# A change to a kernel

A Trainium2 kernel in raw Bass. Each change is traced through the code before it is run; then its result is given, and at the end why.

## The inputs

From the reference program:

~~~python
kernel_name = 'mk_prb_d2_jaxref_r8_a083d4'
~~~

The reference program's inputs, by name, type and shape:

~~~text
L0_attn_hidden_states: float32 [8, 256, 512]
L0_attn_Wqkv: float32 [512, 544]
L0_attn_Wo: float32 [512, 512]
L0_ffn_A: float32 [4, 16, 512]
L0_ffn_B: float32 [4, 512, 16]
L0_ffn_Wr: float32 [4, 512]
L1_attn_Wq: float32 [512, 16, 32]
L1_attn_bq: float32 [16, 32]
L1_attn_Wk: float32 [512, 16, 1]
L1_attn_bk: float32 [16, 1]
L1_attn_Wv: float32 [512, 16, 1]
L1_attn_bv: float32 [16, 1]
L1_ffn_gate_wq: int32 [1792, 512]
L1_ffn_gate_scale: float32 [1792]
L1_ffn_up_wq: int32 [1792, 512]
L1_ffn_up_scale: float32 [1792]
L1_ffn_down_wq: int32 [512, 1792]
L1_ffn_down_scale: float32 [512]
~~~

## The kernel

This version passes the check below. Parts that the changes do not touch are left out, as marked.

~~~python
import math
from contextlib import ExitStack
import numpy as np
import concourse.bass as bass
from concourse import mybir
P = 128
BATCH, SEQ, HID = 8, 256, 512
NH, HD = 32, 16
CHUNK = 512
NCH = BATCH * SEQ // CHUNK
NT = CHUNK // P
NK = HID // P
NB = CHUNK // SEQ
HG = 4
NHG = NH // HG
NE, LR = 4, 16
INTER = 1792
NI = INTER // P
EPS = 1e-5
SCALE = HD ** -0.5
LORA_SCALE = 16.0 / math.sqrt(16.0)
PART_Q = [0, 0, 1, 0, 2, 1]
PART_K = [0, 1, 0, 2, 0, 1]
R_ALIBI = 6 * HD
R_MAX = R_ALIBI + 6
ROWS = R_MAX + 3
TOKC = 2 * HD + NE + NE * LR
C_V, C_L, C_M = HD, 2 * HD, 2 * HD + NE
C1 = 3 * HD
VC = 3 * HD + 1
XS = 256.0
HS = 2.0 ** -17
TR = 4
NJ = SEQ // TR
JT = P // TR
XSLOTS = 6
PSLOTS = 6
ESLOTS = 3
F32, BF16, F16, I32 = mybir.dt.float32, mybir.dt.bfloat16, mybir.dt.float16, mybir.dt.int32
ALU = mybir.AluOpType
ACT = mybir.ActivationFunctionType
AX = mybir.AxisListType
def max_groups():
    out, j = [], 0
    while j < NJ:
        n = 8
        while j + n > NJ or n * TR * (j + n) > 512:
            n -= 1
        out.append((j, n))
        j += n
    return out
N_FFN = 2 * NK + 4
MAXG = max_groups()
NMG = len(MAXG)
LAST = 2 * NCH - 1
ENGINES = ("PE", "ACT", "DVE", "POOL", "SP")
POOL_OF = {"xT0": "A", "tok": "A", "kT": "A", "q": "A", "pv": "A", "attT": "A", "out": "A",
           "xT1": "B", "tok1": "B", "gate": "B", "up": "B", "half": "B", "max": "B", "exp": "E"}
BANKS_OF = {"A": 2, "B": 4, "E": 2}
FREED_BY = {"xT0": "ACT", "kT": "ACT", "attT": "ACT", "exp": "ACT"}
US = {"PE": {"xT0": 0.95, "tok": 2.4, "kT": 0.25, "q": 3.5, "pv": 0.65, "attT": 0.5, "out": 4.6, "xT1": 0.65, "tok1": 1.0,
             "gate": 1.75, "up": 1.75, "half": 3.05, "down": 3.05},
      "ACT": {"start": 3.4, "store": 0.5, "xT0": 0.6, "q": 0.6, "kT": 0.6, "mix": 0.3, "exp": 1.05, "attT": 0.55, "xT1": 0.6,
              "att2": 1.0, "gate": 0.65, "up": 0.65},
      "DVE": {"tables": 1.8, "ln0": 0.85, "xn0": 0.7, "tok": 2.6, "q": 0.75, "mix": 2.4, "mixb": 1.7, "setup0": 1.2, "setup1": 3.2,
              "setup2": 2.5, "setup3": 2.0, "max": 0.55, "nm": 1.7, "exp": 0.86, "pv": 1.1, "out": 0.7, "ln1": 0.85, "xn1": 0.6,
              "xT1": 0.65, "tok1": 0.8, "att1": 4.1, "att2": 1.2, "att3": 3.1, "att4": 2.0, "gate": 0.7, "up": 0.7, "down": 1.4},
      "POOL": {"start": 2.0, "ffn_load": 1.2, "ln0": 1.0, "ln1": 1.0, "setup1": 3.0, "q": 2.7, "exp": 1.17, "att4": 4.2, "up": 1.17},
      "SP": {"x_load": 2.6, "consts": 4.5, "tables": 4.0, "q": 0.7, "gather": 9.0, "gather_first": 4.8, "late_loads": 8.0,
             "nm": 2.0, "x1_load": 0.6, "down": 0.7}}
RANK = {"PE": {"kT": 0, "exp": 1, "pv": 2, "attT": 3, "xT0": 4, "max": 5, "tok": 6, "xT1": 6, "out": 6, "tok1": 7, "q": 7, "down": 8,
               "half": 9, "up": 10, "gate": 11},
        "ACT": {"start": 0, "store": 1, "gate": 1, "kT": 1, "xT0": 2, "attT": 2, "xT1": 2, "mix": 2, "q": 3, "up": 3, "att2": 3,
                "exp": 4},
        "DVE": {"up": 1, "gate": 1, "nm": 1, "exp": 2, "xT1": 2, "tok": 2, "pv": 3, "out": 3, "q": 3, "ln1": 4, "xn1": 4, "tok1": 4,
                "down": 4, "max": 5, "att1": 5, "att2": 5, "att3": 5, "att4": 5, "mix": 6, "mixb": 6, "xn0": 7, "ln0": 7,
                "tables": 8, "setup0": 8, "setup1": 8, "setup2": 8, "setup3": 8},
        "POOL": {"start": 0, "ln0": 1, "ln1": 1, "exp": 2, "up": 2, "q": 3, "att4": 4, "setup1": 5, "ffn_load": 6},
        "SP": {"x_load": 0, "consts": 1, "nm": 1, "q": 1, "tables": 2, "gather_first": 2, "gather": 2, "down": 3, "x1_load": 3, "late_loads": 4}}
def cost(engine, step):
    if engine == "PE" and step[0] == "exp":
        return 0.25 if step[3] == 1 else 0.48
    if engine == "PE" and step[0] == "max":
        j0, count = MAXG[step[2]]
        return 0.06 + count * max(0.11, TR * (j0 + count) / 2400 + 0.015)
    if step == ("gather", 0):
        return US[engine]["gather_first"]
    return US[engine][step[0]]
class Plan:
    def __init__(self):
        self.starts, self.queues = {}, {e: {} for e in ENGINES}
    def add(self, engine, step, *after, at=0.0):
        self.starts[engine, step] = (after, at)
        self.queues[engine].setdefault(step[0], []).append(step)
    def ready(self, engine, step, end, banks):
        after, at = self.starts[engine, step]
        for e, s, gap in after:
            if (e, s) not in end:
                return math.inf
            at = max(at, end[e, s] + gap)
        if engine == "PE" and step[0] in POOL_OF:
            kind = POOL_OF[step[0]]
            if len(banks[kind]) >= BANKS_OF[kind]:
                s = banks[kind][-BANKS_OF[kind]]
                key = (FREED_BY.get(s[0], "DVE"), ("down",) + s[1:] if s[0] == "half" else s)
                if key not in end:
                    return math.inf
                at = max(at, end[key] + 0.1)
        return at
    def run(self):
        end, free, banks = {}, dict.fromkeys(ENGINES, 0.0), {k: [] for k in BANKS_OF}
        orders = {e: [] for e in ENGINES}
        queues = {e: {n: list(q) for n, q in names.items()} for e, names in self.queues.items()}
        while any(queues.values()):
            best = None
            for e in ENGINES:
                heads = [(max(self.ready(e, q[0], end, banks), free[e]), q[0]) for q in queues[e].values()]
                if not heads or min(heads)[0] == math.inf:
                    continue
                t = min(heads)[0]
                step = min((RANK[e][s[0]], s[1:], s) for at, s in heads if at <= t)[2]
                if best is None or t < best[0]:
                    best = (t, e, step)
            assert best, {e: [q[0] for q in names.values()] for e, names in queues.items()}
            t, e, step = best
            queues[e][step[0]].pop(0)
            if not queues[e][step[0]]:
                del queues[e][step[0]]
            end[e, step] = free[e] = t + cost(e, step) * (1.1 if e == "PE" and 40 < t < 100 else 1.0)
            orders[e].append((t, step))
            if e == "PE" and step[0] in POOL_OF:
                banks[POOL_OF[step[0]]].append(step)
        return orders
def pe(*step, gap=0.3):
    return "PE", step, gap
def act(*step, gap=0.2):
    return "ACT", step, gap
def dve(*step, gap=0.15):
    return "DVE", step, gap
def pool(*step, gap=0.2):
    return "POOL", step, gap
def sp(*step, gap=2.5):
    return "SP", step, gap
def lows(i, g, w):
    return [dve("exp", i, g, 2)] if w == 2 else [pool("exp", i, g, w)]
def attention(p, i):
    c, b = i // 2, i % 2
    for n in range(NMG):
        first = [sp("gather", i, gap=3.5), act("kT", c)] + ([sp("tables")] if i == 0 else [])
        p.add("PE", ("max", i, n), *(first if n == 0 else []))
        p.add("DVE", ("max", i, n), pe("max", i, n), *([dve("nm", i - 2)] if i > 1 else []))
    p.add("DVE", ("nm", i), dve("max", i, NMG - 1))
    p.add("SP", ("nm", i), dve("nm", i))
    for g in range(NHG):
        for w in range(3):
            u = 3 * (i * NHG + g) + w
            p.add("PE", ("exp", i, g, w), *([sp("nm", i, gap=2.8)] if g == w == 0 else []))
            after = [pe("exp", i, g, w)]
            if u >= ESLOTS:
                v = u - ESLOTS
                after += lows(v // (3 * NHG), v // 3 % NHG, v % 3)
            if u >= PSLOTS:
                v = (u - PSLOTS) // 3
                after += [pe("pv", v // NHG, v % NHG)]
            p.add("ACT", ("exp", i, g, w), *after)
            p.add("DVE" if w == 2 else "POOL", ("exp", i, g, w), act("exp", i, g, w))
        p.add("PE", ("pv", i, g), *[a for w in range(3) for a in lows(i, g, w)], *([pe("attT", i - 1, 1, gap=0.0)] if i and g == 0 else []))
        p.add("DVE", ("pv", i, g), pe("pv", i, g), *([pe("attT", i - 1, 0), pe("attT", i - 1, 1)] if i and g == 0 else []))
    for k in range(3):
        p.add("PE", ("attT", i, k), dve("pv", i, NHG - 1) if k < 2 else dve("mixb", c), *([pe("out", i - 1, 1, gap=0.0)] if i else []))
        p.add("ACT", ("attT", i, k), pe("attT", i, k), *([pe("out", i - 1, 1)] if i else []))
    for t in (0, 1):
        p.add("PE", ("out", i, t), sp("x1_load", c, 2 * b + t, gap=0.0), act("attT", i, 0), act("attT", i, 1), act("attT", i, 2), sp("late_loads", gap=6.0))
        p.add("DVE", ("out", i, t), pe("out", i, t), sp("x1_load", c, 2 * b + t))
        p.add("DVE", ("ln1", c, 2 * b + t), dve("out", i, t))
        p.add("POOL", ("ln1", c, 2 * b + t), dve("ln1", c, 2 * b + t))
def query(p, c):
    p.add("SP", ("x_load", c), *([pe("q", c - 1, NK - 1)] if c > 1 else []))
    if c == 0:
        p.add("SP", ("consts",))
    for t in range(NT):
        p.add("DVE", ("ln0", c, t), sp("x_load", c, gap=1.0 + 1.5 * t if c == 0 else 2.5))
        p.add("POOL", ("ln0", c, t), dve("ln0", c, t))
        p.add("DVE", ("xn0", c, t), pool("ln0", c, t), *([pe("q", 0, NK - 1)] if c == 1 else []))
        p.add("PE", ("xT0", c, t), dve("xn0", c, t))
        p.add("ACT", ("xT0", c, t), pe("xT0", c, t))
    for w in (0, 1):
        old = [pe("kT", c - 1), dve("mixb", c - 1)] if c else []
        p.add("PE", ("tok", c, w), act("xT0", c, 2 * w), act("xT0", c, 2 * w + 1), *([pe("pv", 2 * c - 3, NHG - 1)] if c > 1 else []),
              *old, at=0 if c else 10.0)
        p.add("DVE", ("tok", c, w), pe("tok", c, w), *old)
    p.add("PE", ("kT", c), dve("tok", c, 1), *([pe("exp", 2 * c - 3, NHG - 1, 2)] if c > 1 else []))
    p.add("ACT", ("kT", c), pe("kT", c))
    for m in range(NK):
        n = c * NK + m
        p.add("PE", ("q", c, m), *[act("xT0", c, t) for t in range(NT)], *([pe("max", 2 * c - 3, 0)] if c > 1 else []),
              *([pe("tok", c, 1, gap=0.0)] if m == NK - 1 else []), at=0 if c else 12.0)
        old = []
        if n >= 2:
            c2, m2 = (n - 2) // NK, (n - 2) % NK
            old = [("ACT", ("store", m2), 2.5) if c2 == 0 and m2 > 1 else sp("q", c2, m2)]
        p.add("ACT", ("q", c, m), pe("q", c, m), *old)
        p.add("DVE", ("q", c, m), act("q", c, m), *([pool("q", (n - 1) // NK, (n - 1) % NK)] if n else []))
        p.add("POOL", ("q", c, m), dve("q", c, m))
# ... lines 205 to 217 left out
def feed_forward(p, c):
    for t in range(NT):
# ... lines 220 to 222 left out
        p.add("DVE", ("xn1", c, t), pool("ln1", c, t), *([pe("up", c - 1, NI - 1)] if c else [dve("setup3")]))
        p.add("PE", ("xT1", c, t), dve("xn1", c, t))
        p.add("ACT", ("xT1", c, t), pe("xT1", c, t))
        p.add("DVE", ("xT1", c, t), act("xT1", c, t))
    for w in (0, 1):
        p.add("PE", ("tok1", c, w), dve("xT1", c, 2 * w), dve("xT1", c, 2 * w + 1))
        p.add("DVE", ("tok1", c, w), pe("tok1", c, w))
    p.add("DVE", ("att1", c), dve("tok1", c, 1), *([dve("down", c - 1, NT - 1)] if c else []))
    p.add("DVE", ("att2", c), dve("att1", c))
    p.add("ACT", ("att2", c), dve("att2", c))
# ... lines 233 to 235 left out
    for i in range(NI):
        p.add("PE", ("gate", c, i), *([dve("xT1", c, t) for t in range(NT)] + ([pe("down", c - 1, NT - 1)] if c else
                                                                               [pool("ffn_load", N_FFN - 1, gap=10.0)]) if i == 0 else []))
        p.add("PE", ("up", c, i), pe("gate", c, i, gap=0.0))
        p.add("ACT", ("gate", c, i), pe("gate", c, i), *([dve("gate", c, i - 2)] if i > 1 else [dve("setup3")]))
        p.add("DVE", ("gate", c, i), act("gate", c, i), *([pool("up", c, i - 2)] if i > 1 else [dve("down", c - 1, NT - 1)] if c else []))
        p.add("DVE", ("up", c, i), pe("up", c, i), dve("gate", c, i), *([dve("att4", c)] if i == NI - 5 else []))
        p.add("ACT", ("up", c, i), dve("up", c, i))
        p.add("POOL", ("up", c, i), act("up", c, i))
    for t in range(NT):
        p.add("PE", ("half", c, t), pool("up", c, NI // 2 - 1), *([pe("up", c, NI - 1, gap=0.0)] if t == 0 else [pe("down", c, t - 1, gap=0.0)]))
        p.add("PE", ("down", c, t), pe("half", c, t, gap=0.0), pool("up", c, NI - 1))
        p.add("DVE", ("down", c, t), pe("down", c, t), pool("att4", c))
        p.add("SP", ("down", c, t), dve("down", c, t))
# ... lines 250 to 271 left out
ORDER = plan()
STEPS = [step for _, step in ORDER["PE"]]
def order_of(engine):
    return [step for _, step in ORDER[engine]]
USE = {}
for _kind in BANKS_OF:
    for _n, _s in enumerate([s for s in STEPS if POOL_OF.get(s[0]) == _kind]):
        USE[_s] = (_kind, _n)
def build(nc, x, wqkv, wo, lora_a, lora_b, wr, wq1, bq1, wk1, bk1, wv1, bv1,
          gate_w, gate_s, up_w, up_s, down_w, down_s, q_rows, k_cols, mask, ident_f, ident_b, tri, out):
    with ExitStack() as ctx:
        def sb(name, shape, dt):
            return ctx.enter_context(nc.sbuf_tensor(name, shape, dt))
        def sem(name):
            return ctx.enter_context(nc.semaphore(name))
        def bank(name):
            return ctx.enter_context(nc.psum_tensor(name, [P, 512], F32))
# ... lines 289 to 310 left out
        xa = sb("xa", [P, NT, HID], F32)
# ... lines 312 to 335 left out
        lm = sb("lm", [P, NT, NE + NE * LR], F32)
        gate = sb("gate", [P, NT, NE], F32)
        gsum = sb("gsum", [P, NT], F32)
        gmx = sb("gmx", [P, NT], F32)
# ... lines 340 to 354 left out
        S = hbuf[:, 1, NI - 4:NI, :].rearrange("p i n -> p (i n)").bitcast(F32)\
# ... lines 356 to 368 left out
        BANKS = {k: [bank(f"{k}_bank{n}") for n in range(BANKS_OF[k])] for k in BANKS_OF}
# ... lines 370 to 379 left out
        FULL = {k: [sem(f"{k}_bank{n}_full") for n in range(BANKS_OF[k])] for k in BANKS_OF}
        FREE = {k: [sem(f"{k}_bank{n}_used") for n in range(BANKS_OF[k])] for k in BANKS_OF}
# ... lines 382 to 398 left out
        def at_least(eng, s, v):
            if v > 0:
                eng.wait_ge(s, v)
        def turn(*step):
            kind, n = USE[step]
            return kind, n % BANKS_OF[kind], n // BANKS_OF[kind]
        def psum(*step):
            kind, bank_, _ = turn(*step)
            return BANKS[kind][bank_]
        def full(*step):
            kind, bank_, _ = turn(*step)
            return FULL[kind][bank_]
        def free(*step):
            kind, bank_, _ = turn(*step)
            return FREE[kind][bank_]
        def wait_full(eng, *step):
            kind, bank_, n = turn(*step)
            eng.wait_ge(FULL[kind][bank_], n + 1)
        def wait_free(eng, *step):
            kind, bank_, n = turn(*step)
            at_least(eng, FREE[kind][bank_], n)
        def wait_used(eng, *step):
            kind, bank_, n = turn(*step)
            eng.wait_ge(FREE[kind][bank_], n + 1)
        def run(engine, steps):
            for name, *args in order_of(engine):
                if name in steps:
                    steps[name](*args)
        def x_in(c, t):
            return x1[:, t, :] if c == 1 else xa[:, t, :]
        x_v = x.rearrange("(c t p) h -> c p t h", p=P, t=NT)
        out_v = out.rearrange("(c t p) h -> c p t h", p=P, t=NT)
        q_dram = nc.dram_tensor("q_parts", [2, NH * HD, 3, NB, SEQ], BF16).ap()
# ... lines 432 to 440 left out
        N_GATHER = len(PART_Q)
        def store_tile(eng, c, m):
            eng.wait_ge(s_qp, c * NK + m + 1)
            eng.dma_start(q_dram[c % 2, m * P:(m + 1) * P, :, :, :],
                          qs[:, m % 2, :, :].rearrange("p a (b t) -> p a b t", b=NB)).then_inc(s_qd[m], 16)
        def gather_heads(eng, i, tiles, parts, g0):
            c, b = i // 2, i % 2
            for m in tiles:
                eng.wait_ge(s_qd[m], 16 * (c + 1))
            h0, h1 = 8 * tiles[0], 8 * (tiles[-1] + 1)
            for g, part in enumerate(parts, g0):
                eng.dma_start(qq[HD * g:HD * g + HD, b, h0:h1, :],
                              q_dram[c % 2, h0 * HD:h1 * HD, part, b, :].rearrange("(h d) t -> d h t", d=HD))\
                   .then_inc(s_gather[b], 16)
        @block.sync
        def _(sp):
            def x_load(c):
                if c > 1:
                    wait_full(sp, "q", c - 1, NK - 1)
                for t in range(NT):
                    sp.dma_start(x_in(c, t), x_v[c][:, t, :]).then_inc(s_xb[t] if c == 1 else s_x[t], 16)
                    if c == 0 and t == 0:
                        sp.dma_start(identf[:, :], ident_f).then_inc(s_id, 16)
            def consts():
                sp.dma_start(kc[:, :, R_ALIBI:ROWS], k_cols).then_inc(s_const, 16)
                sp.dma_start(identb[:, :], ident_b).then_inc(s_const, 16)
                sp.dma_start(maskb[:, :], mask).then_inc(s_const, 16)
                sp.dma_start(pos_nat, q_rows[3:6, :, 0:SEQ].rearrange("a h t -> (a h) t")).then_inc(s_posin, 16)
                for b in range(NB):
                    sp.dma_start(qq[R_ALIBI:R_ALIBI + 3, b, :, :], q_rows[0:3, :, 0:SEQ]).then_inc(s_qrow, 16)
            def tables():
                sp.wait_ge(s_pos, 1)
                for b in range(NB):
                    for a in range(3):
                        sp.dma_start(qq[R_ALIBI + 3 + a:R_ALIBI + 4 + a, b, :, :],
                                     pos_perm[a * NH:(a + 1) * NH, :]).then_inc(s_posq, 16)
            def q(c, m):
                if c or m < 2:
                    store_tile(sp, c, m)
            def gather_first():
                gather_heads(sp, 0, (0, 1), PART_Q, 0)
            def gather(i):
                c, b = i // 2, i % 2
                if i == 0:
                    gather_heads(sp, 0, (2, 3), PART_Q, 0)
                    return
                if c:
                    wait_full(sp, "exp", i - 2, NHG - 1, 2)
                gather_heads(sp, i, (0, 1, 2, 3), PART_Q, 0)
            def late_loads():
                sp.dma_start(wo_sb[:, 0:NK, :], wo.rearrange(kp, p=P)).then_inc(s_wo, 16)
                sp.dma_start(wo_sb[0:NE * LR, NK, :], lora_b).then_inc(s_wo, 16)
                for dst, src in layer1_small:
                    sp.dma_start(dst, src).then_inc(s_w1, 16)
            def nm(i):
                b = i % 2
                sp.wait_ge(s_nmp, i + 1)
                for part in range(3):
                    sp.dma_start(qq[R_MAX + part:R_MAX + part + 1, b, :, :].rearrange("o h (r j) -> o (h r) j", r=TR),
                                 nmp[:, b, part, :]).then_inc(s_nmrow[b], 16)
            def x1_load(c, t):
                T = NT * c + t
                if c == 0:
                    sp.wait_ge(s_xn0, NT + t + 1)
                at_least(sp, s_out[T % XSLOTS], 16 * (T // XSLOTS))
                sp.dma_start(x1[:, T % XSLOTS, :], x_v[c][:, t, :]).then_inc(s_x1[T % XSLOTS], 16)
            def down(c, t):
                T = NT * c + t
                sp.wait_ge(s_y, T + 1)
                sp.dma_start(out_v[c][:, t, :], x1[:, T % XSLOTS, :]).then_inc(s_out[T % XSLOTS], 16)
# ... lines 511 to 515 left out
        def _(pool):
            def start():
                pool.memset(mhalf[:, :], -0.5).then_inc(s_init, 1)
                pool.memset(vv[:, :, :, 3 * HD:VC], 1.0).then_inc(s_init, 1)
                pool.wait_ge(s_init, 2)
                pool.memset(wo_sb[NE * LR:P, NK, :], 0.0).then_inc(s_init, 1)
                pool.wait_ge(s_init, 3)
                pool.memset(attnT[NE * LR:P, NK, :], 0.0).then_inc(s_init, 1)
                pool.wait_ge(s_init, 4)
            def ffn_load(n):
                k = n // 2
                if n < 2 * NK:
                    pool.dma_start(wgu[:, n % 2, k, :], (gate_w, up_w)[n % 2][k * P:(k + 1) * P, :]).then_inc(s_ffn, 16)
                else:
                    cols = slice((n - 2 * NK) * INTER, (n - 2 * NK + 1) * INTER)
                    pool.dma_start(wd[:, :, :].rearrange("p i n -> p (i n)")[:, cols], down_w[:, cols]).then_inc(s_ffn, 16)
            def rstd(n, t, s_var, mv, rs, s_eps, s_rs):
                pool.wait_ge(s_var, n + 1)
                pool.tensor_scalar(rs[:, t:t + 1], mv[:, t, 1:2], EPS, None, ALU.add).then_inc(s_eps, 1)
                pool.wait_ge(s_eps, n + 1)
                pool.tensor_tensor(rs[:, t:t + 1], rs[:, t:t + 1], mhalf[:, t:t + 1], ALU.pow).then_inc(s_rs, 1)
            def ln0(c, t):
                rstd(NT * c + t, t, s_var0, mv0, rs0, s_eps0, s_rs0)
            def ln1(c, t):
                rstd(NT * c + t, t, s_var1, mv1, rs1, s_eps1, s_rs1)
            def setup1():
                pool.wait_ge(s_cmax, 1)
                pool.partition_all_reduce(cmax[:, 1:2], cmax[:, 0:1], P, bass.bass_isa.ReduceOp.max).then_inc(s_call, 1)
            def q(c, m):
                wait_used(pool, "q", c, m)
                pool.tensor_scalar(qs[:, m % 2, 1, :], rq[:, :], 1.0, None, ALU.mult).then_inc(s_qm, 1)
                pool.wait_ge(s_qm, c * NK + m + 1)
                pool.tensor_tensor(qs[:, m % 2, 2, :], rq[:, :], qs[:, m % 2, 1, :], ALU.subtract).then_inc(s_qp, 1)
            def exp(i, g, w):
                u = 3 * (i * NHG + g) + w
                if w < 2:
                    wait_used(pool, "exp", i, g, w)
                    pool.tensor_tensor(probs[:, u % PSLOTS, 1, :], e32[:, w, :], probs[:, u % PSLOTS, 0, :],
                                       ALU.subtract).then_inc(s_lo01, 1)
            def att4(c):
                pool.wait_ge(s_o1, c + 1)
                for t in range(NT):
                    x1v = x1[:, (NT * c + t) % XSLOTS, :].rearrange("p (d h) -> p d h", h=NH)
                    pool.tensor_tensor(x1v, x1v, o1[:, t, :].unsqueeze(2).broadcast_to([P, HD, NH]),
                                       ALU.add).then_inc(s_x1o, 1)
            def up(c, i):
                pool.wait_ge(s_hh, c * NI + i + 1)
                pool.tensor_tensor(hbuf[:, 1, i, :], hf[:, i % 2, :], hbuf[:, 0, i, :], ALU.subtract).then_inc(s_hl, 1)
            run("POOL", {"start": start, "ffn_load": ffn_load, "ln0": ln0, "ln1": ln1, "setup1": setup1, "q": q, "exp": exp,
                         "att4": att4, "up": up})
        @block.scalar
        def _(act):
            def start():
                act.dma_start(wtok[:, :, 0:C_L], wqkv[:, HID:HID + 2 * HD].rearrange(kp, p=P)).then_inc(s_wt, 16)
                act.dma_start(wtok[:, :, C_L:C_M], wr.rearrange(kp, p=P)).then_inc(s_wt, 16)
                act.dma_start(wtok[:, :, C_M:TOKC], lora_a.rearrange(kp, p=P)).then_inc(s_wt, 16)
                act.dma_start(wq_sb[:, :, :], wqkv[:, 0:HID].rearrange(kp, p=P)).then_inc(s_wq, 16)
                act.dma_start(tri_sb[:, :, :], tri).then_inc(s_tri, 16)
            def store(m):
                store_tile(act, 0, m)
            def xT0(c, t):
                wait_full(act, "xT0", c, t)
                act.activation(xa[:, t, :], psum("xT0", c, t)[:, :], ACT.Copy).then_inc(free("xT0", c, t), 1)
            def q(c, m):
                n = c * NK + m
                wait_full(act, "q", c, m)
                if n >= 2:
                    act.wait_ge(s_qd[(m - 2) % NK], 16 * ((n - 2) // NK + 1))
                act.activation(qs[:, m % 2, 0, :].rearrange("p (b r j) -> p b r j", b=NB, r=TR),
                               psum("q", c, m)[:, :].rearrange("p (b j r) -> p b r j", b=NB, r=TR), ACT.Copy,
                               scale=SCALE).then_inc(s_qh, 1)
            def kT(c):
                wait_full(act, "kT", c)
                act.activation(kk[:, c % 2, :], psum("kT", c)[0:ROWS, 0:NT * P // 2].bitcast(BF16), ACT.Copy)\
                   .then_inc(free("kT", c), 1)
            def mix(c):
                act.wait_ge(s_gd, c + 1)
                act.activation(gex[:, :, :], gex[:, :, :], ACT.Exp).then_inc(s_ge, 1)
            def exp(i, g, w):
                n = i * NHG + g
                u = 3 * n + w
                if n:
                    act.wait_ge(s_lo2, n) if w == 2 else act.wait_ge(s_lo01, 2 * n - 1 + w)
                if u >= PSLOTS:
                    last = (u - PSLOTS) // 3
                    wait_full(act, "pv", last // NHG, last % NHG)
                wait_full(act, "exp", i, g, w)
                act.activation(e32[:, w, :], psum("exp", i, g, w)[:, :], ACT.Exp)
                act.activation(probs[:, u % PSLOTS, 0, :], psum("exp", i, g, w)[:, :], ACT.Exp)\
                   .then_inc(free("exp", i, g, w), 1)
            def attT(i, k):
                wait_full(act, "attT", i, k)
                if i:
                    wait_full(act, "out", i - 1, 1)
                if k < 2:
                    act.activation(attnT[:, 2 * k:2 * k + 2, :].rearrange("p k (t j r) -> p (k t) j r", t=2, r=TR),
                                   psum("attT", i, k)[:, :].rearrange("p (x r j) -> p x j r", x=4, r=TR),
                                   ACT.Copy).then_inc(free("attT", i, k), 1)
                else:
                    act.activation(attnT[0:NE * LR, NK, :], psum("attT", i, k)[0:NE * LR, 0:SEQ], ACT.Copy)\
                       .then_inc(free("attT", i, k), 1)
            def xT1(c, t):
                wait_full(act, "xT1", c, t)
                act.activation(xs[:, t, 0, :, :].rearrange("p k n -> p (k n)"), psum("xT1", c, t)[:, :], ACT.Copy,
                               scale=XS).then_inc(s_xh, 1)
            def att2(c):
                act.wait_ge(s_sd, c + 1)
                act.activation(S[:, :, :, :], S[:, :, :, :], ACT.Exp, scale=SCALE).then_inc(s_se, 1)
            def up(c, i):
                wait_used(act, "up", c, i)
                act.activation(hbuf[:, 0, i, :], hf[:, i % 2, :], ACT.Copy).then_inc(s_hh, 1)
            def gate_(c, i):
                if c == 0 and i == 0:
                    act.wait_ge(s_wprep, 1)
                wait_full(act, "gate", c, i)
                if i >= 2:
                    wait_used(act, "gate", c, i - 2)
                act.activation(ebuf[:, i % 2, :], psum("gate", c, i)[:, :], ACT.Tanh, scale=sgx[:, i:i + 1])\
                   .then_inc(s_sig, 1)
            run("ACT", {"start": start, "store": store, "xT0": xT0, "q": q, "kT": kT, "mix": mix, "exp": exp, "attT": attT,
                        "xT1": xT1, "att2": att2, "gate": gate_, "up": up})
        @block.tensor
        def _(pe):
            def xT0(c, t):
                if c == 0 and t == 0:
                    pe.wait_ge(s_id, 16)
                pe.wait_ge(s_xn0, NT * c + t + 1)
                wait_free(pe, "xT0", c, t)
                for k in range(NK):
                    mm = pe.transpose(psum("xT0", c, t)[:, k * P:(k + 1) * P], xa[:, t, k * P:(k + 1) * P], identf[:, :])
                mm.then_inc(full("xT0", c, t), 1)
            def tok(c, w):
                if c == 0 and w == 0:
                    pe.wait_ge(s_wt, 48)
                wait_used(pe, "xT0", c, 2 * w + 1)
                wait_used(pe, "xT0", c, 2 * w)
                wait_free(pe, "tok", c, w)
                for t in (0, 1):
                    for k in range(NK):
                        mm = pe.matmul(psum("tok", c, w)[:, t * TOKC:(t + 1) * TOKC], xT[:, 2 * w + t, k, :],
                                       wtok[:, k, :], start=(k == 0), stop=(k == NK - 1))
                mm.then_inc(full("tok", c, w), 1)
            def kT(c):
                pe.wait_ge(s_kc, 2 * c + 2)
                if c == 0:
                    pe.wait_ge(s_const, 48)
                wait_free(pe, "kT", c)
                kb = psum("kT", c)[0:ROWS, 0:NT * P // 2].bitcast(BF16)
                for t in range(NT):
                    mm = pe.transpose(kb[:, t * P:(t + 1) * P], kc[:, t, :], identb[:, :])
                mm.then_inc(full("kT", c), 1)
            def q(c, m):
                if c == 0 and m == 0:
                    pe.wait_ge(s_wq, 16)
                    for t in range(NT):
                        wait_used(pe, "xT0", c, t)
                wait_free(pe, "q", c, m)
                for k in range(NK):
                    mm = pe.matmul(psum("q", c, m)[:, :].rearrange("p (t n) -> p t n", t=NT),
                                   wq_sb[:, k, m * P:(m + 1) * P], xT[:, :, k, :], start=(k == 0), stop=(k == NK - 1))
                mm.then_inc(full("q", c, m), 1)
            def max_(i, n):
                c, b = i // 2, i % 2
                j0, count = MAXG[n]
                width = TR * (j0 + count)
                if n == 0:
                    wait_used(pe, "kT", c)
                    pe.wait_ge(s_gather[b], 16 * N_GATHER * (c + 1 if b else c + 2))
                if i == 0 and n == 0:
                    pe.wait_ge(s_tab, 2)
                    pe.wait_ge(s_qrow, 16 * NB)
                    pe.wait_ge(s_posq, 48 * NB)
                wait_free(pe, "max", i, n)
                acc = psum("max", i, n)[:, 0:count * width].rearrange("p (g k) -> p g k", g=count)
                pe.matmul(acc[:, :, TR * j0:width], selb[:, :, :].rearrange("p h r -> p (h r)"),
                          mwin[:, 0:count, 0:TR * count], start=True, stop=False, skip_group_check=True)
                for g in range(count):
                    mm = pe.matmul(acc[:, g, :],
                                   qq[0:R_MAX, b, :, :].rearrange("p h (r j) -> p (h r) j", r=TR)[:, :, j0 + g],
                                   kk[0:R_MAX, c % 2, b * SEQ:b * SEQ + width], start=False, stop=True,
                                   skip_group_check=True)
                mm.then_inc(full("max", i, n), 1)
            def exp(i, g, w):
                c, b = i // 2, i % 2
                if g == 0 and w == 0:
                    pe.wait_ge(s_nmrow[b], 48 * (c + 1))
                wait_free(pe, "exp", i, g, w)
                kt, qt = ((0, 0), (0, 1), (1, 1))[w]
                acc = psum("exp", i, g, w)
                if kt == qt:
                    pe.matmul(acc[:, :].rearrange("p (h q) -> p h q", h=HG), maskb[:, :],
                              identp[:, :].unsqueeze(1).broadcast_to([P, HG, P]), start=True, stop=False)
                qv = qq[0:ROWS, b, HG * g:HG * g + HG, :].rearrange("p h (r j) -> p h r j", r=TR)
                pe.matmul(acc[:, :].rearrange("p (h r j) -> p h r j", h=HG, r=TR),
                          kk[0:ROWS, c % 2, b * SEQ + kt * P:b * SEQ + (kt + 1) * P],
                          qv[:, :, :, qt * JT:(qt + 1) * JT],
                          start=(kt != qt), stop=True).then_inc(full("exp", i, g, w), 1)
            def pv(i, g):
                c, b = i // 2, i % 2
                n = i * NHG + g
                wait_free(pe, "pv", i, g)
                pe.wait_ge(s_lo01, 2 * (n + 1))
                pe.wait_ge(s_lo2, n + 1)
                pvb = psum("pv", i, g)[:, 0:2 * HG * VC].rearrange("p (t h d) -> p t h d", t=2, h=HG)
                for j in range(HG):
                    for qt, pairs in ((0, [(0, 0)]), (1, [(1, 0), (2, 1)])):
                        for w, kt in pairs:
                            for part in (0, 1):
                                mm = pe.matmul(pvb[:, qt, j, :], probs[:, (3 * n + w) % PSLOTS, part, j * P:(j + 1) * P],
                                               vv[:, c % 2, 2 * b + kt, :], start=(kt == 0 and part == 0),
                                               stop=(kt == qt and part == 1))
                mm.then_inc(full("pv", i, g), 1)
            def attT(i, k):
                c, b = i // 2, i % 2
                wait_free(pe, "attT", i, k)
                if k < 2:
                    pe.wait_ge(s_norm, (i + 1) * NHG)
                    for kk2 in range(2):
                        for t in range(2):
                            mm = pe.transpose(psum("attT", i, k)[:, (2 * kk2 + t) * P:(2 * kk2 + t + 1) * P],
                                              attn[:, t, (2 * k + kk2) * P:(2 * k + kk2 + 1) * P], identf[:, :])
                else:
                    pe.wait_ge(s_gated, c + 1)
                    pe.wait_ge(s_init, 4)
                    for t in range(2):
                        mm = pe.transpose(psum("attT", i, k)[0:NE * LR, t * P:(t + 1) * P], midz[:, 2 * b + t, :], identf[:, :])
                mm.then_inc(full("attT", i, k), 1)
            def out_(i, t):
                if i == 0 and t == 0:
                    pe.wait_ge(s_wo, 32)
                if t == 0:
                    for k in range(3):
                        wait_used(pe, "attT", i, k)
                wait_free(pe, "out", i, t)
                for k in range(NK + 1):
                    mm = pe.matmul(psum("out", i, t)[:, :], attnT[:, k, t * P:(t + 1) * P], wo_sb[:, k, :],
                                   start=(k == 0), stop=(k == NK))
                mm.then_inc(full("out", i, t), 1)
            def xT1(c, t):
                pe.wait_ge(s_xn1, NT * c + t + 1)
                wait_free(pe, "xT1", c, t)
                for k in range(NK):
                    mm = pe.transpose(psum("xT1", c, t)[:, k * P:(k + 1) * P], xn1[t][:, k * P:(k + 1) * P],
                                      identf[:, :])
                mm.then_inc(full("xT1", c, t), 1)
            def tok1(c, w):
                if c == 0 and w == 0:
                    pe.wait_ge(s_wprep, 1)
                wait_used(pe, "xT1", c, 2 * w)
                wait_used(pe, "xT1", c, 2 * w + 1)
                wait_free(pe, "tok1", c, w)
                for t in (0, 1):
                    for k in range(NK):
                        for part in (0, 1):
                            mm = pe.matmul(psum("tok1", c, w)[:, t * 3 * C1:(t + 1) * 3 * C1],
                                           xs[:, 2 * w + t, part, k, :],
                                           w48[:, k, :, :].rearrange("p a n -> p (a n)"),
                                           start=(k == 0 and part == 0), stop=(k == NK - 1 and part == 1))
                mm.then_inc(full("tok1", c, w), 1)
            def gate_or_up(name, c, i, m):
                wait_free(pe, name, c, i)
                for k in range(NK):
                    for part in (0, 1):
                        mm = pe.matmul(psum(name, c, i)[:, :].rearrange("p (t n) -> p t n", t=NT),
                                       wgu[:, m, k, i * P:(i + 1) * P], xs[:, :, part, k, :],
                                       start=(k == 0 and part == 0), stop=(k == NK - 1 and part == 1))
                mm.then_inc(full(name, c, i), 1)
            def gate_(c, i):
                if i == 0:
                    for t in range(NT):
                        wait_used(pe, "xT1", c, t)
                    if c == 0:
                        pe.wait_ge(s_ffn, 16 * N_FFN)
                gate_or_up("gate", c, i, 0)
            def up(c, i):
                gate_or_up("up", c, i, 1)
            def down_tiles(c, t, tiles):
                for i in tiles:
                    if t == 0:
                        pe.wait_ge(s_hl, c * NI + i + 1)
                    for part in (0, 1):
                        mm = pe.matmul(psum("half", c, t)[:, :], hbuf[:, part, i, t * P:(t + 1) * P], wd[:, i, :],
                                       start=(i == 0 and part == 0), stop=(i == NI - 1 and part == 1))
                return mm
            def half(c, t):
                wait_free(pe, "half", c, t)
                down_tiles(c, t, range(NI // 2))
            def down(c, t):
                down_tiles(c, t, range(NI // 2, NI)).then_inc(full("half", c, t), 1)
            run("PE", {"xT0": xT0, "tok": tok, "kT": kT, "q": q, "max": max_, "exp": exp, "pv": pv, "attT": attT, "out": out_,
                 "xT1": xT1, "tok1": tok1, "gate": gate_, "up": up, "half": half, "down": down})
        @block.vector
        def _(dve):
            linked = [0]
            def link(ins):
                linked[0] += 1
                ins.then_inc(d_v, 1)
                dve.wait_ge(d_v, linked[0])
            def tables():
                dve.wait_ge(s_const, 48)
                dve.tensor_copy(identp[:, :].rearrange("p (r j) -> p r j", r=TR),
                                identb[:, :].rearrange("p (j r) -> p r j", r=TR))
                dve.tensor_reduce(blk[:, :], identb[:, 0:32].rearrange("p (g r) -> p g r", r=TR), AX.X, ALU.add)
                link(dve.tensor_reduce(sel[:, :], identb[:, :].rearrange("p (j r) -> p r j", r=TR), AX.X, ALU.add))
                dve.tensor_copy(selb[:, :, :], sel[:, :].unsqueeze(1).broadcast_to([P, NH, TR])).then_inc(s_tab, 1)
                dve.tensor_tensor(mwin[:, :, :], maskb[:, 0:32].unsqueeze(1).broadcast_to([P, 8, 32]),
                                  blk[:, :].unsqueeze(2).broadcast_to([P, 8, 32]), ALU.mult).then_inc(s_tab, 1)
                dve.wait_ge(s_posin, 16)
                dve.tensor_copy(pos_perm.rearrange("p (r j) -> p r j", r=TR),
                                pos_nat.rearrange("p (j r) -> p r j", r=TR)).then_inc(s_pos, 1)
            def stats(t, n, xin, st, mv, s_var):
                link(dve.bn_stats(st[:, t, :], xin))
                dve.bn_aggr(mv[:, t, :], st[:, t, :]).then_inc(s_var, 1)
            def ln0(c, t):
                dve.wait_ge(s_xb[t] if c == 1 else s_x[t], 16 * max(c, 1) if c != 1 else 16)
                stats(t, NT * c + t, x_in(c, t), st0, mv0, s_var0)
            def xn0(c, t):
                dve.wait_ge(s_rs0, NT * c + t + 1)
                if c == 1 and t == 0:
                    wait_full(dve, "q", 0, NK - 1)
                dve.tensor_scalar(xa[:, t, :], x_in(c, t), mv0[:, t, 0:1], rs0[:, t:t + 1],
                                  ALU.subtract, ALU.mult).then_inc(s_xn0, 1)
            def ln1(c, t):
                wait_used(dve, "out", 2 * c + t // 2, t % 2)
                stats(t, NT * c + t, x1[:, (NT * c + t) % XSLOTS, :], st1, mv1, s_var1)
            def xn1_(c, t):
                dve.wait_ge(s_rs1, NT * c + t + 1)
                if c and t == 0:
                    wait_full(dve, "up", c - 1, NI - 1)
                dve.tensor_scalar(xn1[t], x1[:, (NT * c + t) % XSLOTS, :], mv1[:, t, 0:1], rs1[:, t:t + 1],
                                  ALU.subtract, ALU.mult).then_inc(s_xn1, 1)
# ... lines 847 to 869 left out
            def q(c, m):
                dve.wait_ge(s_qh, c * NK + m + 1)
                at_least(dve, s_qp, c * NK + m)
                for b in range(NB):
                    cols = slice(b * SEQ, (b + 1) * SEQ)
                    sub = dve.scalar_tensor_tensor(out=rq[:, cols].rearrange("p (r j) -> p r j", r=TR),
                                                   in0=psum("q", c, m)[:, cols].rearrange("p (j r) -> p r j", r=TR),
                                                   scalar=SCALE,
                                                   in1=qs[:, m % 2, 0, cols].rearrange("p (r j) -> p r j", r=TR),
                                                   op0=ALU.mult, op1=ALU.subtract)
                sub.then_inc(free("q", c, m), 1)
            def mix(c):
                lg = lm[:, :, 0:NE]
                dve.wait_ge(s_kc, 2 * c + 2)
                link(dve.tensor_reduce(gmx[:, :], lg, AX.X, ALU.max))
                dve.tensor_tensor(gex[:, :, :], lg, gmx[:, :].unsqueeze(2).broadcast_to([P, NT, NE]),
                                  ALU.subtract).then_inc(s_gd, 1)
# ... lines 887 to 896 left out
            def mixb(c):
                dve.wait_ge(s_ge, c + 1)
                link(dve.scalar_tensor_tensor(out=gate[:, :, :], in0=grk[:, :, :], scalar=2.0,
                                              in1=gex[:, :, :], op0=ALU.is_lt, op1=ALU.mult))
                link(dve.tensor_reduce(gsum[:, :], gate[:, :, :], AX.X, ALU.add))
                link(dve.reciprocal(gsum[:, :], gsum[:, :]))
                link(dve.scalar_tensor_tensor(out=gate[:, :, :], in0=gate[:, :, :], scalar=LORA_SCALE,
                                              in1=gsum[:, :].unsqueeze(2).broadcast_to([P, NT, NE]),
                                              op0=ALU.mult, op1=ALU.mult))
                if c:
                    wait_full(dve, "attT", 2 * c - 1, 2)
                dve.tensor_tensor(midz[:, :, :].rearrange("p t (e r) -> p t e r", e=NE),
                                  lm[:, :, NE:NE + NE * LR].rearrange("p t (e r) -> p t e r", e=NE),
                                  gate[:, :, :].unsqueeze(3).broadcast_to([P, NT, NE, LR]),
                                  ALU.mult).then_inc(s_gated, 1)
            def setup0():
                dve.wait_ge(s_w1, 16 * len(layer1_small))
                link(dve.tensor_tensor(sprod[:, :], sg[:, :], su[:, :], ALU.mult))
                link(dve.scalar_tensor_tensor(out=sprod[:, :], in0=sprod[:, :], scalar=-1.0, in1=sprod[:, :],
                                              op0=ALU.mult, op1=ALU.max))
                dve.tensor_reduce(cmax[:, 0:1], sprod[:, :], AX.X, ALU.max).then_inc(s_cmax, 1)
            def setup1():
                link(dve.tensor_reduce(w48f[:, :, 0:HD], wq1_st, AX.X, ALU.add))
                link(dve.tensor_reduce(bias48[:, 0:HD], bq_st, AX.X, ALU.add))
            def setup2():
                link(dve.tensor_copy(w48[:, :, 0, :], w48f[:, :, :]))
                link(dve.tensor_tensor(w48r, w48f[:, :, :], w48[:, :, 0, :], ALU.subtract))
                link(dve.tensor_copy(w48[:, :, 1, :], w48r))
                link(dve.tensor_tensor(w48[:, :, 2, :], w48r, w48[:, :, 1, :], ALU.subtract))
            def setup3():
                dve.tensor_scalar(sgx[:, :], sg[:, :], 0.5 / XS, None, ALU.mult)
                dve.wait_ge(s_call, 1)
                link(dve.tensor_scalar(cmax[:, 2:3], cmax[:, 1:2], 1e-30, None, ALU.max))
                link(dve.reciprocal(cmax[:, 3:4], cmax[:, 2:3]))
                link(dve.tensor_scalar(sux[:, :], su[:, :], cmax[:, 3:4], HS / XS, ALU.mult, ALU.mult))
                link(dve.tensor_tensor(sux[:, :], sux[:, :], sgx[:, :], ALU.mult))
                dve.tensor_scalar(dsb[:, :], dsb[:, :], cmax[:, 2:3], 1.0 / HS, ALU.mult,
                                  ALU.mult).then_inc(s_wprep, 1)
            def max_(i, n):
                j0, count = MAXG[n]
                width = TR * (j0 + count)
                wait_full(dve, "max", i, n)
                dve.tensor_reduce(mx[:, i % 2, j0:j0 + count],
                                  psum("max", i, n)[:, 0:count * width].rearrange("p (g k) -> p g k", g=count), AX.X,
                                  ALU.max).then_inc(free("max", i, n), 1)
            def nm(i):
                c, b = i // 2, i % 2
                wait_used(dve, "max", i, NMG - 1)
                at_least(dve, s_nmrow[b], 48 * c)
                mv = mx[:, b, :]
                link(dve.tensor_scalar(nmp[:, b, 0, :], mv, -1.0, None, ALU.mult))
                link(dve.scalar_tensor_tensor(out=nres[:, :], in0=mv, scalar=-1.0, in1=nmp[:, b, 0, :],
                                              op0=ALU.mult, op1=ALU.subtract))
                link(dve.tensor_copy(nmp[:, b, 1, :], nres[:, :]))
                dve.tensor_tensor(nmp[:, b, 2, :], nres[:, :], nmp[:, b, 1, :], ALU.subtract).then_inc(s_nmp, 1)
            def exp(i, g, w):
                if w < 2:
                    return
                n = i * NHG + g
                u = 3 * n + 2
                wait_used(dve, "exp", i, g, 2)
                dve.tensor_tensor(probs[:, u % PSLOTS, 1, :], e32[:, w, :], probs[:, u % PSLOTS, 0, :],
                                  ALU.subtract).then_inc(s_lo2, 1)
# ... lines 960 to 976 left out
            def out_(i, t):
                T = 2 * i + t
                dve.wait_ge(s_x1[T % XSLOTS], 16 * (T // XSLOTS + 1))
                wait_full(dve, "out", i, t)
                dve.tensor_tensor(x1[:, T % XSLOTS, :], psum("out", i, t)[:, :], x1[:, T % XSLOTS, :],
                                  ALU.add).then_inc(free("out", i, t), 1)
            def xT1(c, t):
                dve.wait_ge(s_xh, NT * c + t + 1)
                dve.scalar_tensor_tensor(out=xs[:, t, 1, :, :].rearrange("p k n -> p (k n)"),
                                         in0=psum("xT1", c, t)[:, :], scalar=XS,
                                         in1=xs[:, t, 0, :, :].rearrange("p k n -> p (k n)"), op0=ALU.mult,
                                         op1=ALU.subtract).then_inc(free("xT1", c, t), 1)
            def tok1(c, w):
                wait_full(dve, "tok1", c, w)
                dve.tensor_reduce(t48[:, 2 * w:2 * w + 2, :],
                                  psum("tok1", c, w)[:, 0:6 * C1].rearrange("p (t a n) -> p t n a", t=2, a=3),
                                  AX.X, ALU.add).then_inc(free("tok1", c, w), 1)
                if w == 1:
                    wait_used(dve, "tok1", c, 0)
                    wait_used(dve, "tok1", c, 1)
                    link(dve.scalar_tensor_tensor(out=t48[:, :, :], in0=t48[:, :, :], scalar=1.0 / XS,
                                                  in1=bias48[:, :].unsqueeze(1).broadcast_to([P, NT, C1]),
                                                  op0=ALU.mult, op1=ALU.add))
            def att1(c):
                q, k = t48[:, :, 0:HD], t48[:, :, HD:2 * HD]
                whole = [P, NT, HD, HD]
                s4 = S[:, :, :, :]
                dve.tensor_reduce(kext[:, 0, :], k, AX.X, ALU.max)
                link(dve.tensor_reduce(kext[:, 1, :], k, AX.X, ALU.min))
                dve.tensor_tensor(m1[:, 0, :, :], q, kext[:, 0, :].unsqueeze(2).broadcast_to([P, NT, HD]), ALU.mult)
                link(dve.tensor_tensor(m1[:, 1, :, :], q, kext[:, 1, :].unsqueeze(2).broadcast_to([P, NT, HD]),
                                       ALU.mult))
                dve.tensor_tensor(m1[:, 0, :, :], m1[:, 0, :, :], m1[:, 1, :, :], ALU.max)
                link(dve.tensor_tensor(s4, q.unsqueeze(3).broadcast_to(whole), k.unsqueeze(2).broadcast_to(whole),
                                       ALU.mult))
            def att2(c):
                whole = [P, NT, HD, HD]
                s4 = S[:, :, :, :]
                dve.tensor_tensor(s4, s4, m1[:, 0, :, :].unsqueeze(3).broadcast_to(whole), ALU.subtract)\
                   .then_inc(s_sd, 1)
            def att3(c):
                v = t48[:, :, 2 * HD:C1]
                s4 = S[:, :, :, :]
                dve.wait_ge(s_se, c + 1)
                link(dve.tensor_reduce(den1[:, :, :], s4, AX.X, ALU.add))
                link(dve.tensor_tensor(s4, s4, v.unsqueeze(2).broadcast_to([P, NT, HD, HD]), ALU.mult))
            def att4(c):
                dve.tensor_reduce(o1[:, :, :], S[:, :, :, :], AX.X, ALU.add).then_inc(s_att1, 1)
                link(dve.reciprocal(den1[:, :, :], den1[:, :, :]))
                dve.wait_ge(s_att1, c + 1)
                dve.tensor_tensor(o1[:, :, :], o1[:, :, :], den1[:, :, :], ALU.mult).then_inc(s_o1, 1)
            def gate_(c, i):
                dve.wait_ge(s_sig, c * NI + i + 1)
                if i >= 2:
                    dve.wait_ge(s_hl, c * NI + i - 1)
                dve.scalar_tensor_tensor(out=hf[:, i % 2, :], in0=ebuf[:, i % 2, :], scalar=1.0,
                                         in1=psum("gate", c, i)[:, :], op0=ALU.add,
                                         op1=ALU.mult).then_inc(free("gate", c, i), 1)
            def up(c, i):
                wait_used(dve, "gate", c, i)
                wait_full(dve, "up", c, i)
                dve.scalar_tensor_tensor(out=hf[:, i % 2, :], in0=psum("up", c, i)[:, :], scalar=sux[:, i:i + 1],
                                         in1=hf[:, i % 2, :], op0=ALU.mult, op1=ALU.mult)\
                   .then_inc(free("up", c, i), 1)
            def down(c, t):
                T = NT * c + t
                wait_full(dve, "half", c, t)
                if t == 0:
                    dve.wait_ge(s_hl, (c + 1) * NI)
                dve.wait_ge(s_x1o, T + 1)
                at_least(dve, s_y, T)
                dve.tensor_tensor(ytmp, psum("half", c, t)[:, :], dsb[:, :], ALU.mult).then_inc(free("half", c, t), 1)
                wait_used(dve, "half", c, t)
                dve.tensor_tensor(x1[:, T % XSLOTS, :], x1[:, T % XSLOTS, :], ytmp, ALU.add).then_inc(s_y, 1)
            run("DVE", {"tables": tables, "ln0": ln0, "xn0": xn0, "ln1": ln1, "xn1": xn1_, "tok": tok, "q": q, "mix": mix, "mixb": mixb,
                        "setup0": setup0, "setup1": setup1, "setup2": setup2, "setup3": setup3, "max": max_, "nm": nm, "exp": exp, "pv": pv, "out": out_, "xT1": xT1, "tok1": tok1,
                        "att1": att1, "att2": att2, "att3": att3, "att4": att4, "gate": gate_, "up": up, "down": down})
def _parts(a, n=3):
    out, rest = [], np.asarray(a, np.float64)
    for _ in range(n):
        p = rest.astype(np.dtype("bfloat16"))
        out.append(p)
        rest = rest - p.astype(np.float64)
    return np.stack(out)
def _constants():
# ... lines 1062 to 1067 left out
    q_rows[3:6] = np.tile(_parts(-slopes[:, None] * pos[None, :]), (1, 1, NB))
# ... lines 1069 to 1072 left out
    return {
# ... lines 1074 to 1077 left out
        "tri": np.tile(np.tril(np.ones((NE, NE), np.float32), -1)[None], (P, 1, 1)),
    }
def kernel(**inputs):
# ... lines 1081 to 1100 left out
    for name, v in laid.items():
        v = np.ascontiguousarray(v)
        arrays[f"in_{name}"] = v
        args.append(nc.dram_tensor(f"in_{name}", v.shape, mybir.dt.from_np(v.dtype), kind="ExternalInput").ap())
    args.append(nc.dram_tensor("out_y", (BATCH * SEQ, HID), F32, kind="ExternalOutput").ap())
# ... lines 1106 to 1109 left out
~~~

## The check

Each version is built for the chip and then run in the instruction-level simulator with its race detector on. The run must end, and the outputs must be finite and agree with the reference within bounds. A version can fail by a data race, a semaphore race, a deadlock, NaN or inf, wrong values, a read of memory that it has not written, or a refusal by the build. The simulator fills memory that was never written with NaN and refuses most reads of bytes that still belong to an earlier tile. The race detector takes semaphore waits and drains, with what follows from them, as order. Queue order serves between TensorE's matmuls and transposes, except in the row-tile case below; on another engine it does not order a compute instruction's write after an earlier compute instruction's read, whatever the distance. It also counts as data races, when nothing orders them, two engines on one PSUM bank and 32-partition quadrant, reads included; two matmuls from different row tiles of one tiling mode into one bank and quadrant; and two Pool instructions in which different Q7 cores both read or both write the same 16 partitions, the cores being counted from each operand's start partition. A wait on an engine's compute instruction covers its earlier compute instructions. Most reads of SBUF or PSUM bytes last written under another tensor's name are refused, padding included.

## Change 1, to the kernel above

~~~diff
--- before.py
+++ after.py
@@ -55,8 +55,8 @@
 LAST = 2 * NCH - 1
 ENGINES = ("PE", "ACT", "DVE", "POOL", "SP")
 POOL_OF = {"xT0": "A", "tok": "A", "kT": "A", "q": "A", "pv": "A", "attT": "A", "out": "A",
-           "xT1": "B", "tok1": "B", "gate": "B", "up": "B", "half": "B", "max": "B", "exp": "E"}
-BANKS_OF = {"A": 2, "B": 4, "E": 2}
+           "xT1": "B", "tok1": "B", "gate": "B", "up": "B", "half": "B", "max": "M", "exp": "E"}
+BANKS_OF = {"A": 2, "B": 2, "M": 2, "E": 2}
 FREED_BY = {"xT0": "ACT", "kT": "ACT", "attT": "ACT", "exp": "ACT"}
 US = {"PE": {"xT0": 0.95, "tok": 2.4, "kT": 0.25, "q": 3.5, "pv": 0.65, "attT": 0.5, "out": 4.6, "xT1": 0.65, "tok1": 1.0,
              "gate": 1.75, "up": 1.75, "half": 3.05, "down": 3.05},
~~~

### Trace

1. Hunk, line by line.
- `POOL_OF`: `max` moves from kind "B" to a new kind "M".
- `BANKS_OF`: B shrinks from 4 banks to 2, M gets 2, and A and E keep 2.
- Touched as a result: `BANKS`, `FULL`, `FREE`, `USE`, and every order that `Plan.run` produces. No engine instruction changes.

2. Space. `bank(...)` is `[P, 512]` F32, which is 2 KiB per partition, one bank. The sum 2+2+2+2 is 8 banks against 8 present; before it was 2+4+2. Semaphores: `FULL` and `FREE` have 8 each, as before. Names such as `M_bank0` are distinct. The budget is met exactly.

3. Does any code assume four B banks? `turn` returns `n % BANKS_OF[kind], n // BANKS_OF[kind]`, and `psum`, `full`, `free` and all waits go through it. `USE` numbers steps per kind in PE order, and "M" comes from `for _kind in BANKS_OF`. The printed lines contain no literal bank index. Lines 356-379 and 382-398 are partly out and are not guessed at.

4. The M ring by hand. `MAXG` starts (0,8), (8,8), (16,5); the second fills 8*4*16 = 512 columns, one full bank.
- `max(0,0)`: n=0, bank 0, `wait_free` value 0.
- `max(0,1)`: bank 1, value 0.
- `max(0,2)`: bank 0, `FREE >= 1`, raised by DVE's `free("max", i, n)`, whose reduce reads that bank.

Each use gives one FULL and one FREE increment, so the last use is the same. In `nm`, `wait_used(dve, "max", i, NMG - 1)` names one bank only. Are the reductions from the other bank covered? They are earlier DVE instructions, and the wait on the last covers them.

5. The B ring by hand, first gates. Taking the gates to begin on an even index: gate 0 in bank 0, up 0 in bank 1, gate 1 in bank 0 after DVE gate 0, up 1 in bank 1 after DVE up 0. A middle trip, i=7, is the same. If xT1 and tok1 shift the parity, the banks swap and nothing else changes. Before DVE gate frees a bank it waits for `s_sig`, so ACT's Tanh read of that bank is over too. For xT1, DVE waits `s_xh` from ACT before its own read and the free.

6. Can two banks deadlock the ring? Freeing gate i needs ACT gate i and Pool `up` i-2, whose PE `up` must already be placed. After gate 1, both `up` 1 and gate 2 want the bank of `up` 0; they become ready together, and RANK 10 beats 11. Even with gate 2 placed first, freeing gate 1 needs no further PE step, and `up` 1 follows. Freeing `half` needs `down`, which takes no bank, and Pool `up` 13, which follows PE `up` 13; `half` t=0 is placed after that. xT1 and tok1 are freed by DVE steps that need no new bank. `half` t=1 follows `down` t=0. No cycle.

7. Do the engine orders match the waits? `Plan.ready` uses the same `BANKS_OF` and requires the freeing step two uses back to be in `end`. All queues are thus cut from one common sequence. The printed real waits (`s_hl`, `s_sig`, `s_x1o`, `s_nmrow`, `s_gather`) have matching `p.add` edges. Parts of `plan`, `query` and `feed_forward` are left out.

8. Was a hazard covered only by the deeper ring? ACT gate(1,0) writes `ebuf` slot 0 with no wait on gate(0,12). PE gate(1,0) follows `down(0,3)` in the plan, and PE `down` at t=0 waited for `s_hl` 14, which follows DVE `up(0,13)` and so gate(0,12). ACT waits for FULL of gate(1,0), so the chain holds without the ring. The same chain covers the gate and up steps' uses of `hf`.

9. Same-engine DVE rewrites under a new order. `mx` is read in `nm` by linked instructions before `max(i+2)`. `nres` is read by `nm`'s last instruction, but the next `nm` opens with a `link`, on a later DVE instruction. `gate` in `mixb` is covered through `s_ge`. `S` over `hbuf` rows NI-4.. is ordered by att4 before DVE `up` NI-5 and by `dve.wait_ge(s_att1, c + 1)`. The rewrite of `lm` in DVE `tok` lies in left-out lines and stays unjudged.

10. PSUM conflicts. Max products and FFN products now lie in different tensors and banks, so fewer pairs share one. `half` may stay open while other PE steps run, but they use other banks, and the Trainium skill limits a first matmul's bit clearing to its own bank.

11. Weighing. No printed line yields a fault. The riskiest new access is gate i+1 writing the bank of gate i right behind it; `wait_free(pe, name, c, i)` on DVE's `free("gate", c, i)` closes it. What remains is a hidden order dependence in the left-out lines. The forecast is a pass.

Verdict before the run: it passes the check (chance of passing: 87 in 100).

### Result

The version failed with a data race.

~~~text
RaceCondition: Single-core race (core 0)
READ(xa) without proper synchronization with prior op WRITE(xa) which is Activation instruction #36, but this READ is only synchronized with Activation instructions through #35.
Prior Instruction I-989 : ACT Activation wait:S[A_bank1_full]>=13 out=[dt.float32@xa_set+1536:[[2048, 128], [1, 512]]] in=[dt.float32@A_bank1_set:[[512, 128], [1, 512]], 0, 1, 0] func=ActivationFunctionType.Copy  update:S[A_bank1_used]++1
Current Instruction I-2719 :  PE Matmult wait:S[A_bank0_used]>=13 out=[dt.float32@A_bank0_set:[[512, 128], [1, 512]]] in=[dt.float32@xa_set:[[2048, 128], [512, 4], [1, 128]], dt.float32@wq_sb_set:[[2048, 128], [1, 128]]] start_tensor_calc=True stop_tensor_calc=False tile_size=(128, 128) tile_position=(0, 0) 
~~~

## Trying a fix

The reader is a PE matmul of `wq_sb` over all four tiles of `xa`, at the start of `wq_sb`: `q(c, 0)`, k=0. The unseen write at offset 1536 is ACT `xT0(c, 3)`. `A_bank1_full` >= 13 makes that A use 25; `A_bank0_used` >= 13 makes the matmul use 26, so nothing in kind A lies between. Its only wait covers use 24, through Activation #35; #36 is uncovered. In PE `q` the `xT0` waits stand under `c == 0 and m == 0`. Later chunks borrowed them from `tok(c, 1)`, which the plan puts only before `q(c, NK - 1)`. The `BANKS_OF` line made `Plan.run` reorder. The repair must wait for all four `xT0` at every chunk's first `q`; constraining the plan would merely hide the missing wait.

~~~diff
--- before.py
+++ after.py
@@ -668,4 +668,5 @@
                 if c == 0 and m == 0:
                     pe.wait_ge(s_wq, 16)
+                if m == 0:
                     for t in range(NT):
                         wait_used(pe, "xT0", c, t)
~~~

Each chunk's `q(c, 0)` now waits for every ACT copy into `xa`, and later `q` steps follow in PE order. The plan already orders `q` after all `xT0`, so no cycle arises; later increments on those banks follow PE's reuse, so the counts stay sound. No space or semaphore is added. The remaining risk is another borrowed order, likely in the left-out DVE `tok` lines, since `tok(c, 1)` can follow `q` steps. A pass is expected. Chance of passing: 83 in 100.

The patched version passed the check.

The run confirms the `xT0` waits for every chunk's first `q`; it was not run on a chip. The patch cures the fault and leaves the bank split whole, giving up nothing beyond the required order. "Later chunks borrowed them from `tok(c, 1)`" guesses at an unprinted order. "would merely hide the missing wait" is false: a plan edge from `tok(c, 1)` to every `q` would bring PE `tok`'s real waits first.

## Why change 1 failed

An edge in `Plan.add` only shapes the order; only an emitted wait orders ACT before PE. The kernel passed before the change, so in each later chunk some wait that PE made after its last `xT0` transpose, up to and including `wait_free` of the first `q`, covered the copy. Which step made that wait is not printed. On a chip PE may read tile 3 while ACT copies it: by the Trainium skill engines synchronise only through semaphores.

The trace in hindsight. Step 7 went wrong. It took "All queues are thus cut from one common sequence" as safety, listed five semaphores and declared their edges matched. It never compared `query`'s edge from `xT0` to `("q", c, m)` with the waits printed in PE `q`.

Step 8 asked the right question, what rested on the old schedule, but tested only `ebuf` and `hf`. Steps 4 to 6 followed the M and B rings; no step visited A, whose steps can also move in the PE order though its bank count does not change.

Step 11 therefore named the wrong riskiest access, and its "No printed line yields a fault" was false: PE `q` and its plan edge are both printed. For the same reason it was wrong to place what remained "in the left-out lines". Step 1's "No engine instruction changes" was false too: the lines of the steps stay, but the banks that the emitted instructions name, their wait counts and their order can change. The counts in steps 2 and 4 hold.

To carry over. When a change reorders a planned kernel, check for every plan edge between engines that guards data that emitted semaphore waits cover it, for later chunks too. The wait may stand in the step itself or in a chain before it, but the chain must hold in the new order. A two-bank ring's wait covers the use two places back and the freeing engine's compute instructions before it, but not by itself the use just before.
